# Layer 0 pair loop: reordering of logits, row sums, attention, transposes and updates on the tensor, scalar, vector and gpsimd engines

A Trainium2 kernel in raw Bass, reviewed for correctness before it was run.

## The reference

~~~python
import numpy as np
import jax
import jax.numpy as jnp
def _softmax(x, axis=-1):
    return jax.nn.softmax(x, axis=axis)
def _gelu(x):
    return jax.nn.gelu(x, approximate=True)
def _silu(x):
    return jax.nn.silu(x)
def _sigmoid(x):
    return jax.nn.sigmoid(x)
def _layernorm(x, axis=-1, eps=1e-05):
    m = jnp.mean(x, axis=axis, keepdims=True)
    v = jnp.var(x, axis=axis, keepdims=True)
    return (x - m) / jnp.sqrt(v + eps)
def _scatter_add(tgt, idx, src, axis=0):
    return tgt.at[idx].add(src)
def _segment_sum(src, seg, n):
    return jax.ops.segment_sum(src, seg, n)
kernel_name = 'mk_adj_resnorm_d2_adj_r2_2d63a9'
def setup_inputs(seed: int=0):
    np.random.seed(seed)
    _w = jnp.asarray
    def _rec_inputs():
        import jax
        import jax.numpy as jnp
        _gk = jax.random.key(seed)
        x = -0.0005207 + 1.001 * jax.random.normal(jax.random.fold_in(_gk, 1), (3327, 128), jnp.float32)
        _a = jax.random.bernoulli(jax.random.fold_in(_gk, 2), 0.00120228, (3327, 3327))
        _a = jnp.logical_or(_a, jnp.swapaxes(_a, -1, -2))
        _a = jnp.logical_or(_a, jnp.eye(3327, dtype=bool))
        _af = _a.astype(jnp.float32)
        _af = _af * jax.random.uniform(jax.random.fold_in(_gk, 3), (3327, 3327), jnp.float32, 0.05, 1)
        adj = _af
        return (x, adj)
    x, adj = _rec_inputs()
    def _L0_gnn_setup():
        import jax, jax.numpy as jnp
        import numpy as np
        D_IN = 128
        D_ATTN = 64
        STEPS = 2
        TOP_P = 0.9
        TAU = 1.0
        LN_EPS = 1e-05
        N_NODES = 4096
        def _top_p_attention(X, W1, W2, W3):
            q = X @ W1.T @ W2.T
            k = X @ W3.T
            logits = q @ k.T / TAU
            probs = jax.nn.softmax(logits, axis=-1)
            idx = jnp.argsort(-probs, axis=-1)
            sp = jnp.take_along_axis(probs, idx, axis=-1)
            cs = jnp.cumsum(sp, axis=-1)
            keep_sorted = cs - sp < TOP_P
            rows = jnp.arange(probs.shape[0])[:, None]
            mask = jnp.zeros(probs.shape, dtype=bool).at[rows, idx].set(keep_sorted)
            A = probs * mask
            return A / jnp.maximum(A.sum(-1, keepdims=True), 1e-12)
        key = jax.random.key(seed)
        ks = jax.random.split(key, 8)
        N, d, da, steps = (N_NODES, D_IN, D_ATTN, STEPS)
        X = jax.random.normal(ks[0], (N, d), dtype=jnp.float32)
        S = jax.random.uniform(ks[1], (N, N), dtype=jnp.float32)
        W1 = jax.random.normal(ks[2], (da, d), dtype=jnp.float32) / np.sqrt(d)
        W2 = jax.random.normal(ks[3], (da, da), dtype=jnp.float32) / np.sqrt(da)
        W3 = jax.random.normal(ks[4], (da, d), dtype=jnp.float32) / np.sqrt(d)
        U1 = jax.random.normal(ks[5], (steps, d, d), dtype=jnp.float32) / np.sqrt(d)
        U2 = jax.random.normal(ks[6], (steps, d, d), dtype=jnp.float32) / np.sqrt(d)
        ln_g = jnp.ones((d,), dtype=jnp.float32)
        ln_b = jnp.zeros((d,), dtype=jnp.float32)
        return {'X': X, 'S': S, 'W1': W1, 'W2': W2, 'W3': W3, 'U1': U1, 'U2': U2, 'ln_g': ln_g, 'ln_b': ln_b}
    _L0_gnn_all = _L0_gnn_setup()
    _L0_gnn_in = {k: v for k, v in _L0_gnn_all.items() if k in ('W1', 'W2', 'W3', 'U1', 'U2', 'ln_g', 'ln_b')}
    del _L0_gnn_all
    def _L1_gnn_setup():
        import jax, jax.numpy as jnp
        import numpy as np
        N, H, HEADS = (2048, 128, 3)
        ALPHA = 0.2
        NEG_INF = -9000000000000000.0
        def _sign_adj(key, n, density):
            k1, k2 = jax.random.split(key)
            mask = jax.random.uniform(k1, (n, n)) < density
            sign = jnp.where(jax.random.uniform(k2, (n, n)) < 0.5, -1.0, 1.0)
            adj = jnp.where(mask, sign, 0.0).astype(jnp.float32)
            idx = jnp.arange(n)
            return adj.at[idx, idx].set(1.0)
        def _gru_cell(x, hstate, Wih, Whh, bih, bhh):
            gi = x @ Wih.T + bih
            gh = hstate @ Whh.T + bhh
            ir, iz, inn = jnp.split(gi, 3, axis=1)
            hr, hz, hn = jnp.split(gh, 3, axis=1)
            r = jax.nn.sigmoid(ir + hr)
            z = jax.nn.sigmoid(iz + hz)
            n = jnp.tanh(inn + r * hn)
            return (1.0 - z) * n + z * hstate
        def _gat_head(h, node_adj, edge_adj, W, a):
            hW = h @ W
            hp = (node_adj > 0).astype(hW.dtype) @ hW
            hm = (node_adj < 0).astype(hW.dtype) @ hW
            e_plus = jax.nn.leaky_relu(jnp.concatenate([hp, hm], axis=1) @ a, ALPHA)[:, 0]
            e_minus = jax.nn.leaky_relu(jnp.concatenate([hm, hp], axis=1) @ a, ALPHA)[:, 0]
            att = jnp.where(edge_adj > 0, e_plus[None, :], NEG_INF)
            att = jnp.where(edge_adj < 0, e_minus[None, :], att)
            att = jax.nn.softmax(att, axis=1)
            return att * edge_adj @ hW
        key = jax.random.key(seed)
        ks = jax.random.split(key, 16)
        std = 0.01
        gain = 1.414
        return {'h': jax.random.normal(ks[0], (N, H), jnp.float32), 'node_adj': _sign_adj(ks[1], N, 0.005), 'edge_adj': _sign_adj(ks[2], N, 0.005), 'gat_W': jax.random.normal(ks[3], (HEADS, H, H), jnp.float32) * (gain / np.sqrt(H, dtype=np.float32)), 'gat_a': jax.random.normal(ks[4], (HEADS, 2 * H, 1), jnp.float32) * 0.1, 'edge_Wih': jax.random.normal(ks[5], (3 * H, H), jnp.float32) * std, 'edge_Whh': jax.random.normal(ks[6], (3 * H, H), jnp.float32) * std, 'edge_bih': jnp.zeros((3 * H,), jnp.float32), 'edge_bhh': jnp.zeros((3 * H,), jnp.float32), 'node_Wih': jax.random.normal(ks[7], (3 * H, H), jnp.float32) * std, 'node_Whh': jax.random.normal(ks[8], (3 * H, H), jnp.float32) * std, 'node_bih': jnp.zeros((3 * H,), jnp.float32), 'node_bhh': jnp.zeros((3 * H,), jnp.float32)}
    _L1_gnn_all = _L1_gnn_setup()
    _L1_gnn_in = {k: v for k, v in _L1_gnn_all.items() if k in ('gat_W', 'gat_a', 'edge_Wih', 'edge_Whh', 'edge_bih', 'edge_bhh', 'node_Wih', 'node_Whh', 'node_bih', 'node_bhh')}
    del _L1_gnn_all
    return {'x': x, 'adj': adj, 'L0_gnn_W1': _L0_gnn_in['W1'], 'L0_gnn_W2': _L0_gnn_in['W2'], 'L0_gnn_W3': _L0_gnn_in['W3'], 'L0_gnn_U1': _L0_gnn_in['U1'], 'L0_gnn_U2': _L0_gnn_in['U2'], 'L0_gnn_ln_g': _L0_gnn_in['ln_g'], 'L0_gnn_ln_b': _L0_gnn_in['ln_b'], 'L1_gnn_gat_W': _L1_gnn_in['gat_W'], 'L1_gnn_gat_a': _L1_gnn_in['gat_a'], 'L1_gnn_edge_Wih': _L1_gnn_in['edge_Wih'], 'L1_gnn_edge_Whh': _L1_gnn_in['edge_Whh'], 'L1_gnn_edge_bih': _L1_gnn_in['edge_bih'], 'L1_gnn_edge_bhh': _L1_gnn_in['edge_bhh'], 'L1_gnn_node_Wih': _L1_gnn_in['node_Wih'], 'L1_gnn_node_Whh': _L1_gnn_in['node_Whh'], 'L1_gnn_node_bih': _L1_gnn_in['node_bih'], 'L1_gnn_node_bhh': _L1_gnn_in['node_bhh']}
def reference(x, adj, L0_gnn_W1, L0_gnn_W2, L0_gnn_W3, L0_gnn_U1, L0_gnn_U2, L0_gnn_ln_g, L0_gnn_ln_b, L1_gnn_gat_W, L1_gnn_gat_a, L1_gnn_edge_Wih, L1_gnn_edge_Whh, L1_gnn_edge_bih, L1_gnn_edge_bhh, L1_gnn_node_Wih, L1_gnn_node_Whh, L1_gnn_node_bih, L1_gnn_node_bhh):
    import jax
    import jax.numpy as jnp
    def _L0_gnn_ref(X, S, W1, W2, W3, U1, U2, ln_g, ln_b):
        import jax, jax.numpy as jnp
        import numpy as np
        D_IN = 128
        D_ATTN = 64
        STEPS = 2
        TOP_P = 0.9
        TAU = 1.0
        LN_EPS = 1e-05
        N_NODES = 4096
        def _top_p_attention(X, W1, W2, W3):
            q = X @ W1.T @ W2.T
            k = X @ W3.T
            logits = q @ k.T / TAU
            probs = jax.nn.softmax(logits, axis=-1)
            idx = jnp.argsort(-probs, axis=-1)
            sp = jnp.take_along_axis(probs, idx, axis=-1)
            cs = jnp.cumsum(sp, axis=-1)
            keep_sorted = cs - sp < TOP_P
            rows = jnp.arange(probs.shape[0])[:, None]
            mask = jnp.zeros(probs.shape, dtype=bool).at[rows, idx].set(keep_sorted)
            A = probs * mask
            return A / jnp.maximum(A.sum(-1, keepdims=True), 1e-12)
        N = X.shape[0]
        R = S + jnp.eye(N, dtype=X.dtype)
        R = R / R.sum(-1, keepdims=True)
        Z = jnp.zeros_like(X)
        Xf = X
        Xa = X
        for n in range(STEPS):
            A = _top_p_attention(Xa, W1, W2, W3)
            Xf = R @ Xf
            Xa = A @ Xa
            Z = Z + Xf @ U1[n].T + Xa @ U2[n].T
        h = X + Z
        mu = h.mean(-1, keepdims=True)
        var = jnp.mean((h - mu) ** 2, axis=-1, keepdims=True)
        return (h - mu) / jnp.sqrt(var + LN_EPS) * ln_g + ln_b
    def _L1_gnn_ref(h, node_adj, edge_adj, gat_W, gat_a, edge_Wih, edge_Whh, edge_bih, edge_bhh, node_Wih, node_Whh, node_bih, node_bhh):
        import jax, jax.numpy as jnp
        import numpy as np
        N, H, HEADS = (2048, 128, 3)
        ALPHA = 0.2
        NEG_INF = -9000000000000000.0
        def _sign_adj(key, n, density):
            k1, k2 = jax.random.split(key)
            mask = jax.random.uniform(k1, (n, n)) < density
            sign = jnp.where(jax.random.uniform(k2, (n, n)) < 0.5, -1.0, 1.0)
            adj = jnp.where(mask, sign, 0.0).astype(jnp.float32)
            idx = jnp.arange(n)
            return adj.at[idx, idx].set(1.0)
        def _gru_cell(x, hstate, Wih, Whh, bih, bhh):
            gi = x @ Wih.T + bih
            gh = hstate @ Whh.T + bhh
            ir, iz, inn = jnp.split(gi, 3, axis=1)
            hr, hz, hn = jnp.split(gh, 3, axis=1)
            r = jax.nn.sigmoid(ir + hr)
            z = jax.nn.sigmoid(iz + hz)
            n = jnp.tanh(inn + r * hn)
            return (1.0 - z) * n + z * hstate
        def _gat_head(h, node_adj, edge_adj, W, a):
            hW = h @ W
            hp = (node_adj > 0).astype(hW.dtype) @ hW
            hm = (node_adj < 0).astype(hW.dtype) @ hW
            e_plus = jax.nn.leaky_relu(jnp.concatenate([hp, hm], axis=1) @ a, ALPHA)[:, 0]
            e_minus = jax.nn.leaky_relu(jnp.concatenate([hm, hp], axis=1) @ a, ALPHA)[:, 0]
            att = jnp.where(edge_adj > 0, e_plus[None, :], NEG_INF)
            att = jnp.where(edge_adj < 0, e_minus[None, :], att)
            att = jax.nn.softmax(att, axis=1)
            return att * edge_adj @ hW
        dn = jnp.diag(node_adj)
        de = jnp.diag(edge_adj)
        idx = jnp.arange(node_adj.shape[0])
        node_adj_norm = node_adj.at[idx, idx].add(-dn)
        edge_adj_norm = edge_adj.at[idx, idx].add(-de)
        node_support = node_adj_norm @ h
        edge_output = _gru_cell(node_support, h, edge_Wih, edge_Whh, edge_bih, edge_bhh)
        edge_support = _gat_head(h, node_adj_norm, edge_adj_norm, gat_W[0], gat_a[0])
        for i in range(1, HEADS):
            edge_support = edge_support + _gat_head(h, node_adj_norm, edge_adj_norm, gat_W[i], gat_a[i])
        edge_support = edge_support / HEADS
        node_output = _gru_cell(edge_support, h, node_Wih, node_Whh, node_bih, node_bhh)
        return de[:, None] * edge_output + dn[:, None] * node_output
    x = _layernorm(x + _L0_gnn_ref(x, adj, L0_gnn_W1, L0_gnn_W2, L0_gnn_W3, L0_gnn_U1, L0_gnn_U2, L0_gnn_ln_g, L0_gnn_ln_b), axis=-1)
    x = _layernorm(x + _L1_gnn_ref(x, adj, adj, L1_gnn_gat_W, L1_gnn_gat_a, L1_gnn_edge_Wih, L1_gnn_edge_Whh, L1_gnn_edge_bih, L1_gnn_edge_bhh, L1_gnn_node_Wih, L1_gnn_node_Whh, L1_gnn_node_bih, L1_gnn_node_bhh), axis=-1)
    return x
_drawn_inputs = setup_inputs
def setup_inputs(seed=0):
    import zlib
    import numpy as np
    out = dict(_drawn_inputs(seed))
    spreads = {'L0_gnn_ln_g': (1.0, 0.2),
     'L0_gnn_ln_b': (0.0, 0.1),
     'L1_gnn_edge_bih': (0.0, 0.423),
     'L1_gnn_edge_bhh': (0.0, 0.729),
     'L1_gnn_node_bih': (0.0, 0.417),
     'L1_gnn_node_bhh': (0.0, 0.645)}
    factors = {'L1_gnn_gat_W': 6.823,
     'L1_gnn_gat_a': 8.0,
     'L1_gnn_edge_Whh': 4.228,
     'L1_gnn_node_Wih': 6.928,
     'L1_gnn_node_Whh': 4.168}
    for name, (base, spread) in spreads.items():
        noise = np.random.default_rng([zlib.crc32(name.encode()), seed]).standard_normal(out[name].shape)
        drawn = base * np.exp(spread * noise) if base else spread * noise
        out[name] = jnp.asarray(drawn.astype(out[name].dtype))
    for name, factor in factors.items():
        out[name] = (out[name] * factor).astype(out[name].dtype)
    return out
~~~

## The kernel before

This version passed the check below.

Parts that the change does not touch are left out, as marked.

~~~python
from contextlib import ExitStack
import concourse.bass as bass
from concourse import mybir
F32 = mybir.dt.float32
I32 = mybir.dt.int32
BF16 = mybir.dt.bfloat16
ALU = mybir.AluOpType
ACT = mybir.ActivationFunctionType
AX = mybir.AxisListType
P = 128
NEG = -9.0e15
EPS = 1e-5
TOP_P = 0.9
BIG_E = 4.0
HALVINGS = (6, 10)
LOW_BITS = 0x37C00000
EXTRACTIONS = (1, 1)
FIRST_STEP = 1 << 26
MANY, MORE, OPEN = 1, 16, 256
def scope(nc, ctx):
    def sb(name, shape, dt=F32):
        return ctx.enter_context(nc.sbuf_tensor(name, shape, dt))
    def ps(name, shape, dt=F32):
        return ctx.enter_context(nc.psum_tensor(name, shape, dt))
    def sem(name):
        return ctx.enter_context(nc.semaphore(name))
# ... lines 27 to 221 left out
def layer0(nc, d, dims, H, ident):
    N, NP, T = dims
    PAIRS = T // 2
    CH = 512
    SEG = (128, 32)
    SEGS = [-(-NP // g) for g in SEG]
    NC = -(-NP // CH)
    DA = d["W2T"].shape[0]
    PROJ = 3 * NC
    STEP_CH = PROJ + T * NC
    def cols(c, end=NP):
        return slice(c * CH, min((c + 1) * CH, end))
    with ExitStack() as ctx:
# ... lines 235 to 237 left out
        XT = sb("XT", [P, NP])
        XR = [sb(f"XR{i}", [P, T, P + 1]) for i in range(3)]
# ... lines 240 to 248 left out
        UT = sb("UT", [P, 2, 2, P])
# ... lines 250 to 259 left out
        accR = ps("accR", [P, P + 1])
        accA = ps("accA", [P, P])
        xt = ps("xt", [P, 2, P])
        zp = ps("zp", [P, P])
        loaded = sem("l0_loaded")
        consts, zeroed = sem("l0_consts"), sem("l0_zeroed")
        adj_loaded = [sem(f"l0_adj_loaded{i}") for i in range(2)]
        adj_free = sem("l0_adj_free")
        qs_ready = sem("l0_qs_ready")
        qs_free = sem("l0_qs_free")
        lg_ready = sem("l0_lg_ready")
        lg_free = sem("l0_lg_free")
        negmax_ready = sem("l0_negmax_ready")
        e_ready = sem("l0_e_ready")
        w_ready = sem("l0_w_ready")
        tr_ready = sem("l0_tr_ready")
        wT_ready = sem("l0_wT_ready")
        wT_free = sem("l0_wT_free")
        accR_ready = sem("l0_accR_ready")
        rawR_ready = sem("l0_rawR_ready")
        sum_ready = sem("l0_sum_ready")
        inv_ready = sem("l0_inv_ready")
        rowR_ready = sem("l0_rowR_ready")
        xtR_ready = sem("l0_xtR_ready")
        xTR_ready = sem("l0_xTR_ready")
        accA_ready = sem("l0_accA_ready")
        rowA_ready = sem("l0_rowA_ready")
        xtA_ready = sem("l0_xtA_ready")
        xTA_ready = sem("l0_xTA_ready")
        z_ready = sem("l0_z_ready")
        zs_ready = sem("l0_zs_ready")
        added = sem("l0_added")
        N_LOADS = 8
        def seq(step, p, slot):
            return (p + step * PAIRS) * 2 + slot
        def over_pairs(eng, pair):
            with eng.Fori(0, (PAIRS - 1) // 2) as pp:
                pair(pp * 2, 0, False)
                pair(pp * 2 + 1, 1, False)
            for p in range((PAIRS - 1) // 2 * 2, PAIRS):
                pair(p, p % 2, p + 1 == PAIRS)
        def chunk(step, p, slot, c):
            return step * STEP_CH + PROJ + (p * 2 + slot) * NC + c
        with nc.Block() as block:
            @block.sync
            def _(eng):
                eng.dma_start(XR[0][:, :, 0:P], d["x_rows"]).then_inc(loaded, 16)
                eng.dma_start(H[:, :, :], d["x_rows"]).then_inc(loaded, 16)
                eng.dma_start(XT[:, :], d["x_t"]).then_inc(loaded, 16)
                eng.dma_start(W1T[:, :], d["W1T"]).then_inc(loaded, 16)
                eng.dma_start(W2T[:, :], d["W2T"]).then_inc(loaded, 16)
                eng.dma_start(W3T[:, :], d["W3T"]).then_inc(loaded, 16)
                eng.dma_start(UT[:, 0, :, :], d["U1T"]).then_inc(loaded, 16)
                eng.dma_start(UT[:, 1, :, :], d["U2T"]).then_inc(loaded, 16)
                for step in range(2):
                    with eng.Fori(0, PAIRS) as p:
                        for k in range(2):
                            eng.wait_ge(adj_free, seq(step, p, k) + 1)
                            eng.dma_start(adj[k][:, :], d["adjT"][bass.ds((p * 2 + k) * P, P), :]).then_inc(adj_loaded[k], 16)
                eng.wait_ge(added, 2 * T)
            @block.gpsimd
            def _(eng):
                eng.memset(ident[:, :], 0.0)
                for k in range(3):
                    eng.memset(XR[k][:, :, P:P + 1], 1.0)
                eng.drain()
                eng.affine_select(out=ident[:, :], in_=ident[:, :], compare_op=ALU.not_equal, fill=1.0,
                                  base=0, pattern=[[-1, P]], channel_multiplier=1)
                eng.drain()
                eng.sem_inc(consts, 1)
                eng.wait_ge(loaded, 16 * N_LOADS)
                for step in range(2):
                    eng.wait_ge(lg_free, 2 + step * STEP_CH + PROJ)
                    def give_q(p, k):
                        eng.wait_ge(qs_free, seq(step, p, k) + 1)
                        eng.tensor_copy(qs[k][0:DA, :], qT[:, bass.ds((p * 2 + k) * P, P)])
                        eng.drain()
                        eng.sem_inc(qs_ready, 1)
                    def add_self(p, k):
                        src = XR[0] if step == 0 else XR[2]
                        eng.wait_ge(rawR_ready, seq(step, p, k) + 2)
                        eng.tensor_tensor(rawR[k][:, :], rawR[k][:, :], src[:, bass.ds(p * 2 + k, 1), :]
                                          .rearrange("p a n -> p (a n)"), ALU.add)
                        eng.drain()
                        eng.sem_inc(sum_ready, 1)
                    def give_rows(p, k):
                        eng.wait_ge(inv_ready, seq(step, p, k) + 1)
                        eng.tensor_tensor(rowR[k][:, :], rawR[k][:, 0:P], inv_sum[k][:, :].to_broadcast([P, P]),
                                          ALU.mult)
                        eng.drain()
                        eng.sem_inc(rowR_ready, 1)
                        if step == 0:
                            eng.tensor_copy(XR[2][:, bass.ds(p * 2 + k, 1), 0:P], rowR[k][:, :].unsqueeze(1))
                    def give_attended(p, k):
                        i = p * 2 + k
                        if step == 0:
                            eng.wait_ge(xTA_ready, seq(step, p, k) + 1)
                            eng.tensor_copy(XR[1][:, bass.ds(i, 1), 0:P], rowA[k][:, :].unsqueeze(1))
                            eng.tensor_copy(XT[:, bass.ds(i * P, P)], xTA[k][:, :])
                        eng.wait_ge(zs_ready, seq(step, p, k) + 2)
                        eng.tensor_tensor(H[:, bass.ds(i, 1), :], H[:, bass.ds(i, 1), :],
                                          zs[k][:, :].unsqueeze(1), ALU.add)
                        eng.drain()
                        eng.sem_inc(added, 1)
                    def pair(p, b, last):
                        add_self(p, 0)
                        add_self(p, 1)
                        if not last:
                            give_q(p + 1, 0)
                            give_q(p + 1, 1)
                        give_rows(p, 0)
                        give_rows(p, 1)
                        give_attended(p, 0)
                        give_attended(p, 1)
                    give_q(0, 0)
                    give_q(0, 1)
                    over_pairs(eng, pair)
            @block.tensor
            def _(eng):
                eng.sem_inc(adj_free, 2)
                eng.sem_inc(qs_free, 2)
                eng.sem_inc(wT_free, 2)
                eng.wait_ge(loaded, 16 * N_LOADS)
                eng.wait_ge(consts, 1)
                eng.wait_ge(zeroed, 1)
                for step in range(2):
                    xf = XR[0] if step == 0 else XR[2]
                    xa = XR[0] if step == 0 else XR[1]
                    def project(which, lhsT, rhs, c):
                        n = step * STEP_CH + which * NC + c
                        eng.wait_ge(lg_free, n + 1)
                        eng.matmul(lg[n % 2][0:DA, 0:rhs.shape[1]], lhsT, rhs, start=True, stop=True)\
                           .then_inc(lg_ready, 1)
                    def logits(p, k):
                        eng.wait_ge(qs_ready, seq(step, p, k) + 1)
                        for c in range(NC):
                            n = chunk(step, p, k, c)
                            bank = chunk(step, 0, k, c) % 2
                            sl = cols(c, N)
                            eng.wait_ge(lg_free, n + 1)
                            eng.matmul(lg[bank][:, 0:sl.stop - sl.start], qs[k][:, :], kT[:, sl],
                                       start=True, stop=True).then_inc(lg_ready, 1)
                        eng.drain()
                        eng.sem_inc(qs_free, 1)
                    def rows(p, k):
                        eng.wait_ge(adj_loaded[k], (p + step * PAIRS + 1) * 16)
                        eng.wait_ge(rawR_ready, seq(step, p, k) + 1)
                        for j in range(T):
                            mm = eng.matmul(accR[:, :], adj[k][:, j * P:(j + 1) * P], xf[:, j, :],
                                            start=(j == 0), stop=(j == T - 1))
                        mm.then_inc(accR_ready, 1)
                        eng.drain()
                        eng.sem_inc(adj_free, 1)
                    def rows_transposed(p, k):
                        eng.wait_ge(rowR_ready, seq(step, p, k) + 1)
                        eng.wait_ge(xTR_ready, seq(step, p, k) + 1)
                        eng.transpose(xt[:, 0, :], rowR[k][:, :], ident[:, :]).then_inc(xtR_ready, 1)
                    def attend(p, b, k):
                        t = seq(step, p, k)
                        eng.wait_ge(w_ready, t + 1)
                        def turn(c):
                            sl = cols(c)
                            for j in range(sl.start // P, sl.stop // P):
                                o = j * P - sl.start
                                mm = eng.transpose(tr[(k * NC + c) % 2][:, o:o + P],
                                                   e[b][k][:, j * P:(j + 1) * P], ident[:, :])
                            mm.then_inc(tr_ready, 1)
                        turn(0)
                        for c in range(NC):
                            if c + 1 < NC:
                                turn(c + 1)
                            eng.wait_ge(wT_ready, t * NC + c + 1)
                            if c == 0:
                                eng.wait_ge(rowA_ready, t + 1)
                            sl = cols(c)
                            for j in range(sl.start // P, sl.stop // P):
                                o = j * P - sl.start
                                mm = eng.matmul(accA[:, :], wT[(k * NC + c) % 2][:, o:o + P], xa[:, j, 0:P],
                                                start=(j == 0), stop=(j == T - 1))
                            if c == NC - 1:
                                mm.then_inc(accA_ready, 1)
                                eng.drain()
                                eng.sem_inc(wT_free, 1)
                            else:
                                mm.then_inc(wT_free, 1)
                    def update(p, k):
                        t = seq(step, p, k)
                        eng.wait_ge(rowA_ready, t + 2)
                        eng.wait_ge(xTR_ready, seq(step, p, 1) + 2)
                        eng.transpose(xt[:, 1, :], rowA[k][:, :], ident[:, :]).then_inc(xtA_ready, 1)
                        eng.wait_ge(zs_ready, t + 1)
                        eng.matmul(zp[:, :], xTR[k][:, :], UT[:, 0, step, :], start=True, stop=False)
                        eng.wait_ge(xTA_ready, t + 1)
                        eng.matmul(zp[:, :], xTA[k][:, :], UT[:, 1, step, :], start=False, stop=True)\
                           .then_inc(z_ready, 1)
                    def pair(p, b, last):
                        rows(p, 0)
                        rows(p, 1)
                        if not last:
                            logits(p + 1, 0)
                            logits(p + 1, 1)
                        rows_transposed(p, 0)
                        rows_transposed(p, 1)
                        for k in range(2):
                            attend(p, b, k)
                            update(p, k)
                    eng.wait_ge(added, step * T)
                    for c in range(NC):
                        project(0, W1T[:, :], XT[:, cols(c)], c)
                    for c in range(NC):
                        eng.wait_ge(lg_free, 2 + step * STEP_CH + c + 1)
                        project(1, W2T[:, :], h1[:, cols(c)], c)
                    for c in range(NC):
                        project(2, W3T[:, :], XT[:, cols(c)], c)
                    eng.wait_ge(lg_free, 2 + step * STEP_CH + PROJ)
                    logits(0, 0)
                    logits(0, 1)
                    over_pairs(eng, pair)
            @block.scalar
            def _(eng):
                eng.sem_inc(lg_free, 2)
                for copied in (rawR_ready, xTR_ready, zs_ready, rowA_ready):
                    eng.sem_inc(copied, 1)
                for step in range(2):
                    def project(which, dst, c):
                        n = step * STEP_CH + which * NC + c
                        eng.wait_ge(lg_ready, n + 1)
                        sl = cols(c)
                        eng.activation(dst[:, sl], lg[n % 2][0:DA, 0:sl.stop - sl.start], ACT.Copy)\
                           .then_inc(lg_free, 1)
                    def copy_logits(p, b, k):
                        for c in range(NC):
                            sl = cols(c, N)
                            eng.wait_ge(lg_ready, chunk(step, p, k, c) + 1)
                            eng.activation(e[b][k][:, sl], lg[chunk(step, 0, k, c) % 2][:, 0:sl.stop - sl.start],
                                           ACT.Copy).then_inc(lg_free, 1)
                    def exps(p, b, k):
                        eng.wait_ge(negmax_ready, seq(step, p, k) + 1)
                        eng.activation(e[b][k][:, 0:N], e[b][k][:, 0:N], ACT.Exp, bias=negmax[k][:, :],
                                       accum_out=works[k]["total"][:, :])
                        tops = works[k]["cand"][:, 0:SEGS[step], :].rearrange("p a b -> p (a b)")
                        eng.activation(tops, tops, ACT.Exp, bias=negmax[k][:, :])
                        eng.drain()
                        eng.sem_inc(e_ready, 1)
                    def copy_rows(p, k):
                        t = seq(step, p, k)
                        eng.wait_ge(accR_ready, t + 1)
                        eng.activation(rawR[k][:, :], accR[:, :], ACT.Copy).then_inc(rawR_ready, 1)
                    def copy_rows_transposed(p, k):
                        t = seq(step, p, k)
                        eng.wait_ge(xtR_ready, t + 1)
                        eng.activation(xTR[k][:, :], xt[:, 0, :], ACT.Copy).then_inc(xTR_ready, 1)
                    def copy_attended(p, k):
                        t = seq(step, p, k)
                        for c in range(NC):
                            sl = cols(c)
                            n = t * NC + c
                            eng.wait_ge(tr_ready, n + 1)
                            eng.wait_ge(wT_free, n + 1)
                            eng.activation(wT[(k * NC + c) % 2][:, 0:sl.stop - sl.start],
                                           tr[(k * NC + c) % 2][:, 0:sl.stop - sl.start],
                                           ACT.Copy).then_inc(wT_ready, 1)
                        eng.wait_ge(accA_ready, t + 1)
                        eng.activation(rowA[k][:, :], accA[:, :], ACT.Copy, scale=inv_kept[k][:, :])\
                           .then_inc(rowA_ready, 1)
                        eng.wait_ge(xtA_ready, t + 1)
                        eng.activation(xTA[k][:, :], xt[:, 1, :], ACT.Copy).then_inc(xTA_ready, 1)
                        eng.wait_ge(z_ready, t + 1)
                        eng.activation(zs[k][:, :], zp[:, :], ACT.Copy).then_inc(zs_ready, 1)
                    def pair(p, b, last):
                        copy_rows(p, 0)
                        copy_rows(p, 1)
                        if not last:
                            copy_logits(p + 1, 1 - b, 0)
                            copy_logits(p + 1, 1 - b, 1)
                        copy_rows_transposed(p, 0)
                        copy_rows_transposed(p, 1)
                        copy_attended(p, 0)
                        if not last:
                            exps(p + 1, 1 - b, 0)
                            exps(p + 1, 1 - b, 1)
                        copy_attended(p, 1)
                    for which, dst in enumerate((h1, qT, kT[0:DA, :])):
                        for c in range(NC):
                            project(which, dst, c)
                    for k in range(2):
                        copy_logits(0, 0, k)
                    for k in range(2):
                        exps(0, 0, k)
                    over_pairs(eng, pair)
            @block.vector
            def _(eng):
                flag = eng.alloc_register("open_flag")
                regs = [eng.alloc_register(f"group_flag{q}") for q in range(4)]
                eng.memset(kT[DA:P, :], 0.0)
                for k in range(2):
                    eng.memset(qs[k][DA:P, :], 0.0)
                for w in works:
                    eng.memset(w["flags"][:, :], 0.0)
                eng.memset(works[0]["zero8"][:, :], 0.0)
                for n in range(8):
                    eng.memset(works[0]["index8"][:, n:n + 1], float(n))
                for tile in e[0] + e[1]:
                    eng.memset(tile[:, N:NP + 8], 0.0)
                eng.drain()
                eng.sem_inc(zeroed, 1)
                for step in range(2):
                    def tops(p, b, k):
                        eng.wait_ge(lg_free, 2 + chunk(step, p, k, NC - 1) + 1)
                        eng.memset(gate[:, :], 0.0)
                        segment_tops(eng, e[b][k][:, 0:N], N, works[k]["cand"], SEG[step])
                        eng.drain()
                        eng.tensor_reduce(rowmax[k][:, :], works[k]["cand"][:, 0:SEGS[step], 0], AX.X, ALU.max)
                        eng.drain()
                        eng.tensor_scalar(negmax[k][:, :], rowmax[k][:, :], -1.0, None, ALU.mult)\
                           .then_inc(negmax_ready, 1)
                    def select(p, b, k):
                        top_p_select(eng, works[k], e[b][k][:, :], NP, flag, regs)
                        eng.reciprocal(inv_kept[k][:, :], works[k]["kept"][:, :]).then_inc(w_ready, 1)
                    def pair(p, b, last):
                        eng.wait_ge(e_ready, seq(step, p, 1) + 1)
                        start_search(eng, works, SEGS[step], HALVINGS[step], EXTRACTIONS[step])
                        spread_flags(eng, works)
                        select(p, b, 0)
                        for r in range(2):
                            eng.wait_ge(sum_ready, seq(step, p, r) + 1)
                            eng.reciprocal(inv_sum[r][:, :], rawR[r][:, P:P + 1]).then_inc(inv_ready, 1)
                        if not last:
                            tops(p + 1, 1 - b, 0)
                            tops(p + 1, 1 - b, 1)
                        select(p, b, 1)
                    tops(0, 0, 0)
                    tops(0, 0, 1)
                    over_pairs(eng, pair)
def layernorm_rows(eng, x, sq, stat, rstd, std_ready, var_ready, turn, T):
    def spread(v):
        return v[:, :].unsqueeze(2).to_broadcast([P, T, P])
    eng.tensor_reduce(stat[:, :], x[:, :, :], AX.X, ALU.add)
    eng.drain()
    eng.tensor_scalar(stat[:, :], stat[:, :], 1.0 / P, None, ALU.mult)
    eng.drain()
    eng.tensor_tensor(x[:, :, :], x[:, :, :], spread(stat), ALU.subtract)
    eng.drain()
    eng.tensor_tensor(sq[:, :, :], x[:, :, :], x[:, :, :], ALU.mult)
    eng.drain()
    eng.tensor_reduce(stat[:, :], sq[:, :, :], AX.X, ALU.add)
    eng.drain()
    eng.tensor_scalar(stat[:, :], stat[:, :], 1.0 / P, EPS, ALU.mult, ALU.add).then_inc(var_ready, 1)
    eng.wait_ge(std_ready, turn)
    eng.reciprocal(rstd[:, :], stat[:, :])
    eng.drain()
    eng.tensor_tensor(x[:, :, :], x[:, :, :], spread(rstd), ALU.mult)
    eng.drain()
def roots(eng, stat, std_ready, var_ready, turns):
    for n in range(turns):
        eng.wait_ge(var_ready, n + 1)
        eng.activation(stat[:, :], stat[:, :], ACT.Sqrt).then_inc(std_ready, 1)
def normalize(nc, d, dims, H):
    N, NP, T = dims
    with ExitStack() as ctx:
        sb, ps, sem = scope(nc, ctx)
        X = sb("ln_x", [P, T, P])
        sq = sb("ln_sq", [P, T, P])
        g = sb("ln_gain", [P, P])
        b = sb("ln_bias", [P, P])
        stat = sb("ln_stat", [P, T])
        rstd = sb("ln_rstd", [P, T])
        loaded, var_ready, std_ready = sem("ln_loaded"), sem("ln_var_ready"), sem("ln_std_ready")
        with nc.Block() as block:
            @block.sync
            def _(eng):
                eng.dma_start(X[:, :, :], d["x_rows"]).then_inc(loaded, 16)
                eng.dma_start(g[:, :], d["ln_g"].partition_broadcast(P)).then_inc(loaded, 16)
                eng.dma_start(b[:, :], d["ln_b"].partition_broadcast(P)).then_inc(loaded, 16)
            @block.scalar
            def _(eng):
                roots(eng, stat, std_ready, var_ready, 2)
            @block.vector
            def _(eng):
                def over_tiles(v):
                    return v[:, :].unsqueeze(1).to_broadcast([P, T, P])
                layernorm_rows(eng, H, sq, stat, rstd, std_ready, var_ready, 1, T)
                eng.wait_ge(loaded, 48)
                eng.tensor_tensor(H[:, :, :], H[:, :, :], over_tiles(g), ALU.mult)
                eng.drain()
                eng.tensor_tensor(H[:, :, :], H[:, :, :], over_tiles(b), ALU.add)
                eng.drain()
                eng.tensor_tensor(H[:, :, :], H[:, :, :], X[:, :, :], ALU.add)
                eng.drain()
                layernorm_rows(eng, H, sq, stat, rstd, std_ready, var_ready, 2, T)
def graph_sums(nc, d, dims, H, ident, diag, epm, negs):
    N, NP, T = dims
    HEADS = 3
    BUFS = 4
    with ExitStack() as ctx:
        sb, ps, sem = scope(nc, ctx)
        hT = sb("hT", [P, NP])
        nsT = sb("nsT", [P, NP])
        stored = sem("g_stored")
        adj = [sb(f"g_adj{i}", [P, NP]) for i in range(BUFS)]
        pos = [sb(f"pos{i}", [P, NP], BF16) for i in range(2)]
        neg = [sb(f"neg{i}", [P, NP], BF16) for i in range(2)]
        dblock = [sb(f"dblock{i}", [P, P]) for i in range(2)]
        dsum = [sb(f"dsum{i}", [P, 1]) for i in range(2)]
        WT = sb("gat_WT_s", [P, HEADS, P])
        av = sb("gat_a_s", [P, HEADS, 2])
        V = sb("V", [P, 3, HEADS])
        Y = sb("Y", [P, T, 3, 9], BF16)
        y0 = sb("y0", [P, T, 9])
        y1 = sb("y1", [P, T, 9])
        ones = sb("ones_bf", [P, 1], BF16)
        raw = sb("raw_e", [P, T, 18])
        esum = sb("esum", [P, T, 6])
        tp = [ps(f"g_tp{i}", [P, 512]) for i in range(2)]
        vp = ps("g_vp", [P, 3, 2])
        yp = ps("g_yp", [P, T, 9])
        sp = [tp[k][:, 0:P] for k in range(2)]
        ep = [tp[k][:, P:P + 18] for k in range(2)]
        np_ = [tp[k][:, P + 18:P + 19] for k in range(2)]
        loaded = sem("g_loaded")
        adj_loaded = [sem(f"g_adj_loaded{i}") for i in range(BUFS)]
        adj_free = sem("g_adj_free")
        mask_free = sem("g_mask_free")
        ones_ready = sem("g_ones_ready")
        hT_turned, hT_ready = sem("g_hT_turned"), sem("g_hT_ready")
        v_summed, v_ready = sem("g_v_summed"), sem("g_v_ready")
        y_summed, y_ready = sem("g_y_summed"), sem("g_y_ready")
        mask_ready = sem("g_mask_ready")
        sums_ready = sem("g_sums_ready")
        sums_copied = sem("g_sums_copied")
        NC = -(-T // 4)
        def over_tiles(eng, tile):
            with eng.Fori(0, T // BUFS) as r:
                for q in range(BUFS):
# ... lines 694 to 808 left out
def attention(nc, d, dims, H, ident, epm, negs, gsT):
    N, NP, T = dims
    HEADS = 3
    PAIRS = T // 2
    NC = -(-NP // 512)
    HALF = NP // 2
    RING = 3
    with ExitStack() as ctx:
        sb, ps, sem = scope(nc, ctx)
        EB = sb("EB", [P, 2 * HEADS, NP])
# ... lines 819 to 823 left out
        W = sb("gat_W_s", [P, HEADS, P])
# ... lines 825 to 829 left out
        inv = [sb(f"a_inv{i}", [P, 1]) for i in range(HEADS)]
        rows = sb("a_rows", [P, P])
        rowsT = sb("a_rowsT", [P, HEADS, P])
        w = {"flags": sb("a_flags", [P, 32]), "flags_t": sb("a_flags_t", [P, 32]),
# ... lines 834 to 856 left out
        sup_copied = sem("a_sup_copied")
        def seq(p, k, h):
            return (p * 2 + k) * HEADS + h
        def ring(k, h, c):
            return ((k * HEADS + h) * NC + c) % RING
        with nc.Block() as block:
# ... lines 863 to 871 left out
            def _(eng):
# ... lines 873 to 885 left out
                def finish(p, k, h):
                    q = seq(p, k, h)
                    eng.wait_ge(rows_ready, q + 2)
                    eng.wait_ge(rowsT_ready, q + 1)
                    eng.transpose(rt[:, :], rows[:, :], ident[:, :]).then_inc(rt_ready, 1)
                    if h == HEADS - 1:
                        eng.wait_ge(rowsT_ready, q + 2)
# ... lines 893 to 897 left out
                def head(p, k, h, before):
                    q = seq(p, k, h)
                    eng.wait_ge(weight_ready, q + 1)
                    def turn(c):
# ... lines 902 to 907 left out
                    for c in range(NC):
                        if c + RING - 1 < NC:
                            turn(c + RING - 1)
                        if c == 3 and before is not None:
                            finish(*before)
                        eng.wait_ge(pT_ready, q * NC + c + 1)
# ... lines 914 to 936 left out
            def _(eng):
# ... lines 938 to 945 left out
                def exp(p, k, h, part):
                    sl = slice(0, HALF) if part == 0 else slice(HALF, NP)
                    if part == 0:
                        eng.wait_ge(logit_ready, seq(p, k, h) + 1)
                    eng.activation(prob[h][:, sl], prob[h][:, sl], ACT.Exp, bias=negmax[h][:, :],
                                   accum_out=den[h][:, part:part + 1])
# ... lines 952 to 954 left out
                def finish(p, k, h):
                    q = seq(p, k, h)
                    t = p * 2 + k
                    eng.wait_ge(rt_ready, q + 1)
# ... lines 959 to 966 left out
                def copies(p, k, h, before, ahead):
                    q = seq(p, k, h)
                    for c in range(NC):
                        n = min(512, NP - c * 512)
                        eng.wait_ge(tr_ready, q * NC + c + 1)
                        eng.wait_ge(pT_free, q * NC + c + 1)
                        eng.activation(pT[ring(k, h, c)][:, 0:n], tr[ring(k, h, c)][:, 0:n], ACT.Copy)\
                           .then_inc(pT_ready, 1)
                        if c == 4 and before is not None:
                            finish(*before)
                        if c in (1, 3) and ahead is not None:
                            exp(*ahead, c // 2)
                    eng.wait_ge(acc_ready, q + 1)
                    eng.wait_ge(inv_ready, q + 1)
                    eng.activation(rows[:, :], acc[:, :], ACT.Copy, scale=inv[h][:, :]).then_inc(rows_ready, 1)
                order = [(k, h) for k in range(2) for h in range(HEADS)]
                AHEAD = 2
                def pair(p, before, last):
                    for n, (k, h) in enumerate(order):
                        if n + AHEAD < len(order):
                            ahead = (p, *order[n + AHEAD])
                        else:
                            ahead = None if last else (p + 1, *order[n + AHEAD - len(order)])
                        copies(p, k, h, before, ahead)
                        before = (p, k, h)
# ... lines 992 to 1000 left out
            def _(eng):
                eng.sem_inc(adj_free, 2)
                with eng.Fori(0, PAIRS) as p:
                    for k in range(2):
                        for h in range(HEADS):
                            eng.wait_ge(exp_ready, seq(p, k, h) + 1)
                            eng.tensor_tensor(prob[h][:, :], prob[h][:, :], adj[k][:, :], ALU.mult)
                            eng.drain()
# ... lines 1009 to 1011 left out
            def _(eng):
# ... lines 1013 to 1029 left out
                def logits(p, k, h):
                    eng.wait_ge(prob_free, seq(p, k, h) + 1)
                    eng.memset(gate[:, :], 0.0)
                    eng.tensor_tensor_reduce(prob[h][:, :], off[:, :], EB[:, h, :], 1.0, -3.0e38,
# ... lines 1034 to 1044 left out
                def inverse(p, k, h):
                    eng.wait_ge(exp_ready, seq(p, k, h) + 1)
                    eng.tensor_reduce(inv[h][:, :], den[h][:, :], AX.X, ALU.add)
                    eng.drain()
                    eng.reciprocal(inv[h][:, :], inv[h][:, :]).then_inc(inv_ready, 1)
                def pair(p, before):
                    for k in range(2):
                        for h in range(HEADS):
                            if h == 0:
                                without_diagonal(p, k)
                            logits(p, k, h)
                            if before is not None:
                                inverse(*before)
                            before = (p, k, h)
# ... lines 1059 to 1062 left out
def gates_and_output(nc, d, dims, H, ident, diag, gsT):
    N, NP, T = dims
    PAIRS = T // 2
    G = 4
    with ExitStack() as ctx:
# ... lines 1068 to 1073 left out
        O = sb("O", [P, T, P])
# ... lines 1075 to 1102 left out
        with nc.Block() as block:
# ... lines 1104 to 1134 left out
            def _(eng):
                eng.wait_ge(loaded, 16 * 11)
                eng.wait_ge(ones_ready, 1)
                def sums(p, b):
# ... lines 1139 to 1142 left out
                    RZ, NN = slice(0, 2 * P), slice(2 * P, 3 * P)
# ... lines 1144 to 1212 left out
def program(nc, d, dims):
    N, NP, T = dims
    with ExitStack() as ctx:
        sb, ps, sem = scope(nc, ctx)
        H = sb("H", [P, T, P])
# ... lines 1218 to 1227 left out
def kernel(x, adj, L0_gnn_W1, L0_gnn_W2, L0_gnn_W3, L0_gnn_U1, L0_gnn_U2, L0_gnn_ln_g, L0_gnn_ln_b,
# ... lines 1229 to 1234 left out
    N, D = x.shape
    T = -(-N // P)
    T += T % 2
    NP = T * P
    rows = np.concatenate([x] + [x[-1:]] * (NP - N), axis=0)
    adj_rows = np.zeros((NP, NP), adj.dtype)
    adj_rows[:N, :N] = adj
    arrays = {
        "x_rows": rows,
        "x_t": c(rows.T),
        "adj": adj_rows,
        "adjT": c(adj_rows.reshape(T, P, T, P).transpose(0, 3, 2, 1)).reshape(NP, NP),
# ... lines 1247 to 1258 left out
    d = {name[3:]: nc.dram_tensor(name, a.shape, F32, kind="ExternalInput").ap() for name, a in arrays.items()}
    d["x_rows"] = d["x_rows"].rearrange("(t p) d -> p t d", p=P)
    d["nsT"] = nc.dram_tensor("nsT_scratch", (P, NP), F32, kind="Internal").ap()
    d["out"] = nc.dram_tensor("out_rows", (N, D), F32, kind="ExternalOutput").ap()
# ... lines 1263 to 1266 left out
~~~

## The change

The change reschedules one trip of layer 0's pair loop on four engines so that the next pair's logits come first and less time is lost waiting. The row-sum normalisation, which goes from scalar to gpsimd to vector and back to gpsimd, is now overlapped with the attention matmuls of slot 0. For this, `rows_transposed` moves behind `attend(p, b, 0)`, and the scalar copies of the update are split off into `copy_update`. On the vector engine, `tops(p + 1, 1 - b, 0)` runs before the reciprocals of the row sums, so the scalar engine can start the next exponentials sooner.

~~~diff
--- before.py
+++ after.py
@@ -361,13 +361,13 @@
                                           zs[k][:, :].unsqueeze(1), ALU.add)
                         eng.drain()
                         eng.sem_inc(added, 1)
                     def pair(p, b, last):
-                        add_self(p, 0)
-                        add_self(p, 1)
                         if not last:
                             give_q(p + 1, 0)
                             give_q(p + 1, 1)
+                        add_self(p, 0)
+                        add_self(p, 1)
                         give_rows(p, 0)
                         give_rows(p, 1)
                         give_attended(p, 0)
                         give_attended(p, 1)
@@ -452,18 +452,19 @@
                         eng.wait_ge(xTA_ready, t + 1)
                         eng.matmul(zp[:, :], xTA[k][:, :], UT[:, 1, step, :], start=False, stop=True)\
                            .then_inc(z_ready, 1)
                     def pair(p, b, last):
-                        rows(p, 0)
-                        rows(p, 1)
                         if not last:
                             logits(p + 1, 0)
                             logits(p + 1, 1)
+                        rows(p, 0)
+                        rows(p, 1)
+                        attend(p, b, 0)
                         rows_transposed(p, 0)
                         rows_transposed(p, 1)
-                        for k in range(2):
-                            attend(p, b, k)
-                            update(p, k)
+                        update(p, 0)
+                        attend(p, b, 1)
+                        update(p, 1)
                     eng.wait_ge(added, step * T)
                     for c in range(NC):
                         project(0, W1T[:, :], XT[:, cols(c)], c)
                     for c in range(NC):
@@ -521,25 +522,30 @@
                                            ACT.Copy).then_inc(wT_ready, 1)
                         eng.wait_ge(accA_ready, t + 1)
                         eng.activation(rowA[k][:, :], accA[:, :], ACT.Copy, scale=inv_kept[k][:, :])\
                            .then_inc(rowA_ready, 1)
+                    def copy_update(p, k):
+                        t = seq(step, p, k)
                         eng.wait_ge(xtA_ready, t + 1)
                         eng.activation(xTA[k][:, :], xt[:, 1, :], ACT.Copy).then_inc(xTA_ready, 1)
                         eng.wait_ge(z_ready, t + 1)
                         eng.activation(zs[k][:, :], zp[:, :], ACT.Copy).then_inc(zs_ready, 1)
                     def pair(p, b, last):
-                        copy_rows(p, 0)
-                        copy_rows(p, 1)
                         if not last:
                             copy_logits(p + 1, 1 - b, 0)
                             copy_logits(p + 1, 1 - b, 1)
-                        copy_rows_transposed(p, 0)
-                        copy_rows_transposed(p, 1)
+                        copy_rows(p, 0)
+                        copy_rows(p, 1)
                         copy_attended(p, 0)
                         if not last:
                             exps(p + 1, 1 - b, 0)
+                        copy_rows_transposed(p, 0)
+                        copy_rows_transposed(p, 1)
+                        copy_update(p, 0)
+                        if not last:
                             exps(p + 1, 1 - b, 1)
                         copy_attended(p, 1)
+                        copy_update(p, 1)
                     for which, dst in enumerate((h1, qT, kT[0:DA, :])):
                         for c in range(NC):
                             project(which, dst, c)
                     for k in range(2):
@@ -580,13 +586,14 @@
                         eng.wait_ge(e_ready, seq(step, p, 1) + 1)
                         start_search(eng, works, SEGS[step], HALVINGS[step], EXTRACTIONS[step])
                         spread_flags(eng, works)
                         select(p, b, 0)
+                        if not last:
+                            tops(p + 1, 1 - b, 0)
                         for r in range(2):
                             eng.wait_ge(sum_ready, seq(step, p, r) + 1)
                             eng.reciprocal(inv_sum[r][:, :], rawR[r][:, P:P + 1]).then_inc(inv_ready, 1)
                         if not last:
-                            tops(p + 1, 1 - b, 0)
                             tops(p + 1, 1 - b, 1)
                         select(p, b, 1)
                     tops(0, 0, 0)
                     tops(0, 0, 1)
~~~

## The check

The check is the build for the chip, then a run in the instruction-level simulator with its race detector on. The run must end, and the outputs must be finite and agree with the reference within bounds. The ways it can end:

A. it passes
B. a data race: two accesses to the same memory (SBUF, PSUM or DRAM) that nothing orders, a PSUM bank conflict among them
C. a semaphore race: a wait that different increments can meet, or an increment or clear that is not ordered with a wait and can change what the wait sees
D. deadlock or hang: instructions wait on each other for ever, whether the build finds the cycle, the simulator stops, or the run times out
E. NaN or inf turns up in an output or on the way
F. wrong values: finite, but they differ from the reference by more than the check allows
G. a read of memory that was never written or still holds another tile's data, or an access out of bounds
H. the build refuses the kernel: no space, an operand or instruction that the hardware rules do not allow, or a check of the builder such as low-precision accumulation
I. the chip stops the program with an error

## The review, before the run

Sizes: N=3327, T=26, NP=3328, PAIRS=13, NC=7. `over_pairs` runs p=0..11 in the loop, then p=12 with `last=True`.

**Deadlock.** For a non-last trip:
- `give_q(p+1)` needs only `qs_free` from the previous logits. `logits(p+1)` and `copy_logits(p+1)` then follow on PE and ACT.
- The vector engine's early `tops(p+1,0)` needs only those copies.
- `rows`, `copy_rows`, `add_self`, the reciprocals and `give_rows` do not depend on `attend`.
- `attend(p,0)` needs `select(p,0)`, which comes first on the vector engine. `exps(p+1,1)` needs `tops(p+1,1)`, which follows the reciprocals.

No cycle appears, and the last trip only drops steps.

**Counts.** No increment is added or removed. `rowA_ready`, `xTR_ready`, `zs_ready` and `rawR_ready` still start at 1 and gain one per slot.

**PSUM.**
- `lg` and `tr` keep their bank parity and waits.
- `xt[:,0]` and `xt[:,1]` belong to one tensor. `update` waits for `xTR_ready` at `seq(step, p, 1) + 2`, so both copies out of half 0 are done first. The next `rows_transposed` follows the PE's own wait on `xTA_ready`.
- `accR`, `accA` and `zp` keep their guards.

**SBUF reuse found safe.**
- `e[1-b]`: ACT has met every `tr_ready` of pair p-1 before `copy_logits(p+1)`.
- `rawR`, `zs`, `xTA`, and `xTR`: ACT rewrites the first three only after an `xtR_ready` that implies `rowR_ready`, hence past the gpsimd reads. For `xTR` ACT has already met `z_ready`.
- `rowR`: gpsimd has met `zs_ready`, which follows the PE transpose.
- `inv_kept[1]` at p=12: `sum_ready` from pair 12 follows `copy_rows(12)`, which follows `copy_attended(11,1)` on ACT.
- `cand`, `total` and `negmax`: the order of `select` and `tops` on the vector engine is unchanged.

**`rowA[k]`, the place that deserves least trust.**
ACT writes it in `copy_attended`. PE reads it in `update`. In step 0 gpsimd also reads it: `eng.tensor_copy(XR[1][:, bass.ds(i, 1), 0:P], rowA[k][:, :].unsqueeze(1))`. No semaphore directly returns that gpsimd read to ACT; `added` is awaited only by PE between steps and by sync at the end. Protection is therefore indirect.

In the old order PE ran `rows_transposed(p+1)` before `attend(p+1,0)`. Its wait on `rowR_ready` meant gpsimd had reached `give_rows(p+1)`, past `give_attended(p)`. ACT's next write of `rowA[0]`, behind `accA_ready`, was covered.

In the new order `attend(p+1,0)` comes first, and that chain is gone for slot 0. In the middle of the loop another covers it: PE first runs `logits(p+2)`, which waits for `qs_ready` from `give_q(p+2)`. Gpsimd issues this at the top of pair p+1, after `give_attended(p)` and its drain.

At p+1=12 `if not last` removes both `give_q` and `logits`. ACT then reaches the write of `rowA[0]` through these waits:
- `accR_ready`, from PE after `adj_loaded` and `rawR_ready`;
- `tr_ready`, from PE after `w_ready` of `select(12,0)`, itself after `e_ready`;
- `wT_free` and `accA_ready`, from PE.

None comes from gpsimd later than `give_rows(11,1)`: PE last saw `rowR_ready` of (11,1), and the vector engine last saw `sum_ready` of (11,1). The read of `rowA[0]` in `give_attended(11,0)` comes after both. Nothing orders it before ACT's `eng.activation(rowA[k][:, :], accA[:, :], ACT.Copy, scale=...)` for (12,0).

Slot 1 is safe, because `copy_attended(12,1)` follows `copy_rows_transposed(12)`. Step 1 is safe, because gpsimd does not read `rowA` there and PE's wait on `added` between the steps covers the reads of step 0.

As the Trainium skill's Big Picture page states, engines run in parallel and synchronise only through semaphores. In time the read probably finishes well before the write, so values would likely be right. A detector that asks for a semaphore path should still report it.

**Numerics, shapes and dtypes.** The arithmetic and access patterns are unchanged.

A 14%, B 77%, C 2%, D 2%, E 0.5%, F 2%, G 1%, H 1%, I 0.5%

Forecast: B.

## The result

The version failed with a data race.

~~~text
RaceCondition: Single-core race (core 0)
WRITE(rowA0) without proper synchronization with prior op READ(rowA0) which is Pool instruction #181, but this WRITE is only synchronized with Pool instructions through #179.
Prior Instruction I-323 :  PL TensorCopy out=[dt.float32@XR1_set:R[Pool_tmp_324][[3354, 128], [1, 128]]] in=[dt.float32@rowA0_set:[[128, 128], [1, 128]]] 
Current Instruction I-2958 : ACT Activation wait:S[l0_accA_ready]>=25 out=[dt.float32@rowA0_set:[[128, 128], [1, 128]]] in=[dt.float32@accA_set:[[128, 128], [1, 128]], 0, dt.float32@scalars0_set+27:[[28, 128], [1, 1]], 0] func=ActivationFunctionType.Copy  update:S[l0_rowA_ready]++1
~~~

## The repair

A later version passed the same check. Against the failing version:

~~~diff
--- before.py
+++ after.py
@@ -277,18 +277,19 @@
         wT_free = sem("l0_wT_free")
         accR_ready = sem("l0_accR_ready")
         rawR_ready = sem("l0_rawR_ready")
         sum_ready = sem("l0_sum_ready")
         inv_ready = sem("l0_inv_ready")
         rowR_ready = sem("l0_rowR_ready")
         xtR_ready = sem("l0_xtR_ready")
         xTR_ready = sem("l0_xTR_ready")
         accA_ready = sem("l0_accA_ready")
+        rowA_free = sem("l0_rowA_free")
         rowA_ready = sem("l0_rowA_ready")
         xtA_ready = sem("l0_xtA_ready")
         xTA_ready = sem("l0_xTA_ready")
         z_ready = sem("l0_z_ready")
         zs_ready = sem("l0_zs_ready")
         added = sem("l0_added")
         N_LOADS = 8
         def seq(step, p, slot):
             return (p + step * PAIRS) * 2 + slot
@@ -313,18 +314,19 @@
                 eng.dma_start(UT[:, 1, :, :], d["U2T"]).then_inc(loaded, 16)
                 for step in range(2):
                     with eng.Fori(0, PAIRS) as p:
                         for k in range(2):
                             eng.wait_ge(adj_free, seq(step, p, k) + 1)
                             eng.dma_start(adj[k][:, :], d["adjT"][bass.ds((p * 2 + k) * P, P), :]).then_inc(adj_loaded[k], 16)
                 eng.wait_ge(added, 2 * T)
             @block.gpsimd
             def _(eng):
+                eng.sem_inc(rowA_free, 2)
                 eng.memset(ident[:, :], 0.0)
                 for k in range(3):
                     eng.memset(XR[k][:, :, P:P + 1], 1.0)
                 eng.drain()
                 eng.affine_select(out=ident[:, :], in_=ident[:, :], compare_op=ALU.not_equal, fill=1.0,
                                   base=0, pattern=[[-1, P]], channel_multiplier=1)
                 eng.drain()
                 eng.sem_inc(consts, 1)
                 eng.wait_ge(loaded, 16 * N_LOADS)
@@ -354,18 +356,19 @@
                         i = p * 2 + k
                         if step == 0:
                             eng.wait_ge(xTA_ready, seq(step, p, k) + 1)
                             eng.tensor_copy(XR[1][:, bass.ds(i, 1), 0:P], rowA[k][:, :].unsqueeze(1))
                             eng.tensor_copy(XT[:, bass.ds(i * P, P)], xTA[k][:, :])
                         eng.wait_ge(zs_ready, seq(step, p, k) + 2)
                         eng.tensor_tensor(H[:, bass.ds(i, 1), :], H[:, bass.ds(i, 1), :],
                                           zs[k][:, :].unsqueeze(1), ALU.add)
                         eng.drain()
+                        eng.sem_inc(rowA_free, 1)
                         eng.sem_inc(added, 1)
                     def pair(p, b, last):
                         if not last:
                             give_q(p + 1, 0)
                             give_q(p + 1, 1)
                         add_self(p, 0)
                         add_self(p, 1)
                         give_rows(p, 0)
                         give_rows(p, 1)
@@ -515,18 +518,19 @@
                         for c in range(NC):
                             sl = cols(c)
                             n = t * NC + c
                             eng.wait_ge(tr_ready, n + 1)
                             eng.wait_ge(wT_free, n + 1)
                             eng.activation(wT[(k * NC + c) % 2][:, 0:sl.stop - sl.start],
                                            tr[(k * NC + c) % 2][:, 0:sl.stop - sl.start],
                                            ACT.Copy).then_inc(wT_ready, 1)
                         eng.wait_ge(accA_ready, t + 1)
+                        eng.wait_ge(rowA_free, t + 1)
                         eng.activation(rowA[k][:, :], accA[:, :], ACT.Copy, scale=inv_kept[k][:, :])\
                            .then_inc(rowA_ready, 1)
                     def copy_update(p, k):
                         t = seq(step, p, k)
                         eng.wait_ge(xtA_ready, t + 1)
                         eng.activation(xTA[k][:, :], xt[:, 1, :], ACT.Copy).then_inc(xTA_ready, 1)
                         eng.wait_ge(z_ready, t + 1)
                         eng.activation(zs[k][:, :], zp[:, :], ACT.Copy).then_inc(zs_ready, 1)
                     def pair(p, b, last):
~~~

## Which parts matter

Each of these was run through the same check:

- only the part of the repair at lines 286 to 286 (from `rowA_ready = sem("l0_rowA_ready")`) of the failing version: failed with a data race, as before
- the repair without its part at lines 322 to 322 (from `eng.memset(ident[:, :], 0.0)`) of the failing version: deadlocked ("DeadlockException: Deadlock detected! / simulate(): machine quiescent with 17 timeline(s) still parked — deadlock: /   core 0 I-20035: parked on SemWait { wait: SyncWait { sync_type: semaphore, id: 105, ant_name: Some("l0_adj_free"), wait_mode: sem_ge_reg, wait_value: None, wait_reg: Some("SP_tmp_67") }, receive_overhead_ns: 0 }")
- the repair without its part at lines 363 to 363 (from `eng.sem_inc(added, 1)`) of the failing version: deadlocked ("DeadlockException: Deadlock detected! / simulate(): machine quiescent with 17 timeline(s) still parked — deadlock: /   core 0 I-1237: parked on DeviceAcquire { device: Engine { engine: PE, component: WAIT_STAGE }, role: OTHER, parts: DeviceParts { mask: 65535, mode: 0 } }")
- the repair without its part at lines 524 to 524 (from `eng.activation(rowA[k][:, :], accA[:, :], ACT.Copy, scale=inv_kept[k][`) of the failing version: failed with a data race, as before

## Why

**The fault.** In step 0, gpsimd reads `rowA[k]` in `give_attended`: `eng.tensor_copy(XR[1][:, bass.ds(i, 1), 0:P], rowA[k][:, :].unsqueeze(1))`. ACT overwrites that buffer one pair later in `copy_attended`. No semaphore tells ACT that the read is over, so safety rested on indirect paths, and the change removed one.

**The trip.** The failing write waits for `S[l0_accA_ready]>=25`. The code waits for `t + 1`, so t = 24, which `seq` gives for step 0, p = 12, slot 0. This is the last pair (PAIRS = 13), issued with `last` true.

**Old order.** PE ran `rows_transposed(p, 0)` before `attend`, and ACT ran `copy_rows_transposed` before `copy_attended`. The wait on `rowR_ready` for pair 12 showed that gpsimd had reached `give_rows(12, 0)`, past all of `give_attended(11, ·)`.

**New order.** `attend(p, b, 0)` and `copy_attended(p, 0)` come first. For non-last pairs the gap is filled by `give_q(p + 1, ·)` and `logits(p + 1, ·)`, because `qs_ready` comes from gpsimd after the previous pair's `give_attended`. On pair 12, `if not last` drops both.

The newest gpsimd progress that ACT can then infer is `rowR_ready` of (11, 1). After the multiply and drain published there, gpsimd issues the copy into `XR[2]` and then the read of `rowA[0]` for (11, 0). This fits the message: synchronised "through #179", while the read is #181. The copy that reads it writes `XR1` at a register offset (`R[Pool_tmp_324]`), so it belongs to the `Fori` body. Slot 0 reads of pairs up to 10 precede `give_rows(11, 1)` and are ordered, which leaves (11, 0).

**The repair.** `rowA_free` starts at 2, one credit per buffer, and rises by one after the drain in each `give_attended`. ACT waits for `t + 1` before writing. At t = 24 it needs 25, that is 2 + 23 increments, and the 23rd is t = 22, slot 0 of pair 11. The wait therefore demands exactly the read that raced. It is a real ordering, not a silenced check.

**What the partial runs show.**
- The declaration alone, and the repair without ACT's wait, both fail with the race as before. The wait does the ordering.
- Without `eng.sem_inc(rowA_free, 2)` the kernel deadlocks. In code order, ACT's wait for `rowA_free >= 1` stands in `copy_attended(0, 0)`, before `copy_update(0, 0)`. Gpsimd's increment stands at the end of `give_attended(0, 0)`, behind its wait on `xTA_ready`, which `copy_update(0, 0)` raises. So ACT waits for gpsimd and gpsimd waits for ACT.
- Without the increment in `give_attended` the semaphore stays at 2. ACT passes t = 0 and t = 1 and stops at t = 2, which needs 3. No instruction is left that raises it.

The declaration is needed only because the other three lines use it. The repair leaves the new order untouched.

By the code, the split into `copy_update`, the move of `tops` on the vector engine, and the swap of `give_q` with `add_self` have nothing to do with this race. No run separates them.

**Not settled.** The run stopped at the report, so nothing shows whether the values would have been wrong. Guarding slot 0 of step 0 only would seem enough by the code (not run).

## On a chip

By the code the hazard is real: if gpsimd were late enough, tile 22 of `XR[1]` would take the attended rows of tile 24 and feed them into step 1, with nothing in the code to detect it. The Trainium skill's Big Picture page says that engines run in parallel and synchronise only through semaphores, so nothing on a chip would hold ACT back for that read. Between `xTA_ready` of (11, 0) and the write ACT still has `exps` for (12, 1), `copy_attended(11, 1)`, `copy_update(11, 1)`, the `copy_rows` of pair 12 and the `wT` copies of (12, 0) to do, so harm may be rare; no run on a chip is shown.

## The review in hindsight

The review was right about the letter, the buffer, both instructions and the trip. The deciding step was to ask, for `rowA[k]`, what returns gpsimd's read to ACT, to find "No semaphore directly returns that gpsimd read to ACT", and then to follow the indirect chain separately for middle trips and for `last`.

Listing every wait before the write on pair 12 gave "None comes from gpsimd later than `give_rows(11,1)`". The tool's #179 against #181 fits this: the `XR[2]` copy and then the `rowA` read follow the `rowR_ready` increment there.

Its remark that the values "would likely be right" remains untested, and it rightly did not let timing decide the forecast. The clearing of slot 1 agrees with the code, but no run isolates it, since the repair guards both slots.

## What to carry to other kernels

When work on several engines is reordered, list for each reused buffer every reader and the wait that returns that reader to the next writer. If the path runs through a semaphore meant for other data, moving that wait later can remove the protection without changing any count. Trace the last trip separately, because steps dropped under `if not last` may carry the only remaining ordering. A free semaphore for the buffer needs its initial credits if, as here, the wait is for `t + 1` from the first use, its increment after the read has completed (here behind a drain) and its wait before the write: leaving out either increment deadlocked here, and leaving out the wait left the race.
